# A change to a kernel

A Trainium2 kernel in raw Bass. Each change is traced through the code before it is run; then its result is given, and at the end why.

## The inputs

From the reference program:

~~~python
kernel_name = 'mk_adj_resnorm_d4_adj_r2_c87d3d'
~~~

The reference program's inputs, by name, type and shape:

~~~text
x: float32 [128, 64, 384]
adj: float32 [128, 64, 64]
L0_gnn_Wq: float32 [384, 384]
L0_gnn_Wk: float32 [384, 384]
L0_gnn_Wv: float32 [384, 384]
L0_gnn_bv: float32 [384]
L0_gnn_Wo: float32 [384, 384]
L0_gnn_bo: float32 [384]
L1_gnn_Wq: float32 [384, 384]
L1_gnn_bq: float32 [384]
L1_gnn_Wk: float32 [384, 384]
L1_gnn_bk: float32 [384]
L1_gnn_Wv: float32 [384, 384]
L1_gnn_bv: float32 [384]
L1_gnn_beta: float32 []
L2_gnn_Wl: float32 [2, 384, 384]
L2_gnn_bl: float32 [2, 384]
L2_gnn_Ws: float32 [2, 384, 384]
L2_gnn_bs: float32 [2, 384]
L2_gnn_Wr: float32 [2, 384, 384]
L2_gnn_br: float32 [2, 384]
L2_gnn_ln_w: float32 [2, 384]
L2_gnn_ln_b: float32 [2, 384]
L3_gnn_Wq: float32 [384, 384]
L3_gnn_Wk: float32 [384, 384]
L3_gnn_Wv: float32 [384, 384]
L3_gnn_bv: float32 [384]
L3_gnn_Wo: float32 [384, 384]
L3_gnn_bo: float32 [384]
~~~

## The kernel

This version passes the check below. Parts that the changes do not touch are left out, as marked.

~~~python
from contextlib import ExitStack
import concourse.bass as bass
from concourse import mybir
F32 = mybir.dt.float32
F32R = mybir.dt.float32r
ALU = mybir.AluOpType
ACT = mybir.ActivationFunctionType
AX = mybir.AxisListType
P = 128
NODES = 64
D = 384
KT = D // P
# ... lines 13 to 15 left out
UNITS = 4
# ... lines 17 to 22 left out
def counted(value):
    return not isinstance(value, int) or value > 0
def inside(index, count):
    return not isinstance(index, int) or 0 <= index < count
def over_groups(eng, groups, group):
    pairs = groups // 2
    for par in range(2):
        group(par, 0, par)
    with eng.Fori(1, pairs - 1) as pair:
        for par in range(2):
            group(pair * 2 + par, pair, par)
    for par in range(2):
        group(groups - 2 + par, pairs - 1, par)
class Shared:
    def __init__(self, nc, ctx, first_mats):
# ... lines 38 to 44 left out
        self.epst = sb("epst", [P, 1])
# ... lines 46 to 55 left out
        with nc.Block() as block:
# ... lines 57 to 60 left out
            def _(pool):
# ... lines 62 to 64 left out
                nc.gpsimd.memset(self.epst[:, :], LN_EPS).then_inc(c_const, 1)
                nc.gpsimd.memset(self.epsi[:, :], LN_EPS_INNER).then_inc(c_const, 1)
                pool.wait_ge(c_const, 5)
                nc.gpsimd.affine_select(out=self.ident[:, :], in_=self.ones[:, :], compare_op=ALU.is_equal, fill=0.0,
# ... lines 69 to 82 left out
    def load(self, sp, mats, free=None):
# ... lines 84 to 88 left out
class Pass:
# ... lines 90 to 93 left out
    def ps(self, name, shape):
# ... lines 95 to 98 left out
def attention_pass(nc, tag, src, dst, adj, weights, scale, transposed, wo, bv, bo, beta, edge_factor, groups,
                   shared, next_mats):
    units = groups * UNITS
# ... lines 102 to 105 left out
    src_u = src.rearrange("(i u p) d -> i u p d", u=UNITS, p=P)
    dst_u = dst.rearrange("(i u p) d -> i u p d", u=UNITS, p=P)
    with ExitStack() as ctx:
# ... lines 109 to 111 left out
        mhalf, epst = shared.mhalf, shared.epst
# ... lines 113 to 130 left out
        oT = [a.sb(f"oT{b}", [P, 2, KT, P], F32R) for b in range(2)] if wo else None
        scaled = None if wo else [a.sb(f"scaled{b}", [P, D]) for b in range(2)]
        xr = [a.sb(f"xr{b}", [P, D]) for b in range(2)]
# ... lines 134 to 136 left out
        ps_s = a.ps("ps_s", [P, 2 * 512])
        logits = ps_s[:, 8:8 + HEADS * HEAD_STEP].rearrange("p (h x) -> p h x", x=HEAD_STEP)
        ps_t = a.ps("ps_t", [P, 2 * 512])
        ps_o = a.ps("ps_o", [P, 512])
        ps_y = a.ps("ps_y", [P, 512])
        ps_p = [a.ps(f"ps_p{b}", [P, 512]) for b in range(2)]
# ... lines 143 to 148 left out
        s_xr = [a.sem(f"s_xr{b}") for b in range(2)]
# ... lines 150 to 156 left out
        dve_m0, dve_rinv, dve_res, dve_bn, dve_mv, dve_y = (
            a.sem(x) for x in ("dve_m0", "dve_rinv", "dve_res", "dve_bn", "dve_mv", "dve_y"))
        pool_sub, pool_p, pool_ve, pool_rs, pool_v, pool_xr, pool_res = (
            a.sem(x) for x in ("pool_sub", "pool_p", "pool_ve", "pool_rs", "pool_v", "pool_xr", "pool_res"))
# ... lines 161 to 165 left out
        def exists(i, pos):
            return inside(i + (2 if AHEAD[pos][0] == "x" else 1), groups)
# ... lines 168 to 178 left out
        def _(sp):
# ... lines 180 to 182 left out
                heads = bv.rearrange("(a h o d) -> a h o d", a=1, o=2, d=32)[:, :, odd, :]
                sp.dma_start(bvs[64 * odd:64 * odd + 64, :, 32 * odd:32 * odd + 32],
                             heads.to_broadcast([64, PAIRS, 32])).then_inc(s_small, 16)
            if bo is not None:
                sp.dma_start(bos[:, :], bo.rearrange("(a d) -> a d", a=1).to_broadcast([P, D])).then_inc(s_small, 16)
            for j, b in enumerate(row_bias_cols or ()):
                sp.dma_start(qkb[:, j, :], b.rearrange("(t p) -> p t", p=P),
                             allow_slow_non_contiguous=True).then_inc(s_small, 16)
            if beta is not None:
                sp.dma_start(betas[:, :], beta.to_broadcast([P, 1])).then_inc(s_small, 16)
            sp.dma_start(edge[0][:, :, :], adj_g[0]).then_inc(s_edge[0], 16)
# ... lines 194 to 199 stand in the diff
                    sp.dma_start(dst_u[i, s], yo[s % 2][:, :]).then_inc(s_out[s % 2], 16)
            def group(i, pair, par):
                for s in range(UNITS):
                    n = i * UNITS + s
                    if s == 0 and inside(i + 1, groups):
                        if counted((i - 1) * UNITS + UNITS):
                            sp.wait_ge(dve_sc, (i - 1) * UNITS + UNITS)
                        sp.dma_start(edge[1 - par][:, :, :], adj_g[i + 1]).then_inc(s_edge[1 - par], 16)
# ... lines 208 to 221 stand in the diff
                sp.wait_ge(s_out[b], 16 * (units // 2))
        @block.gpsimd
        def _(pool):
            def rstd(n, b):
                if inside(n, units):
                    pool.wait_ge(dve_mv, n + 1)
                    nc.gpsimd.tensor_tensor(ln[b][:, 8:9], ln[b][:, 7:8], epst[:, :], ALU.add).then_inc(pool_ve, 1)
                    pool.wait_ge(pool_ve, n + 1)
                    nc.gpsimd.tensor_tensor(ln[b][:, 9:10], ln[b][:, 8:9], mhalf[:, :], ALU.pow).then_inc(pool_rs, 1)
            def value_bias(n, par, s):
                pool.wait_ge(act_v, n + 1)
# ... lines 233 to 235 left out
            def output_bias(n, count, b):
                if not inside(n, units) or bo is None:
                    return
                pool.wait_ge(s_xr[b], 16 * (count + 1))
                nc.gpsimd.tensor_tensor(xr[b][:, :], xr[b][:, :], bos[:, :], ALU.add).then_inc(pool_xr, 1)
            def add_rows(n, count, b):
                if not inside(n, units):
                    return
                pool.wait_ge(s_xr[b], 16 * (count + 1))
                pool.wait_ge(dve_o, n + 1)
                if counted(n - 1):
                    pool.wait_ge(dve_y, n - 1)
                nc.gpsimd.tensor_tensor(res[b][:, :], scaled[b][:, :], xr[b][:, :], ALU.add).then_inc(pool_res, 1)
            pool.wait_ge(s_small, 16 * n_small)
# ... lines 250 to 256 stand in the diff
                    nc.gpsimd.tensor_tensor(pr[b][:, :, :], sc[b][:, :, :],
                                            st[b][:, 0, :].unsqueeze(2).to_broadcast([P, HEADS, NODES]),
# ... lines 259 to 276 stand in the diff
            if transposed:
                for m in range(NM):
                    pe.wait_ge(s_raw[m], loaded[m])
                    for t in range(KT):
                        step = m * KT + t
                        if counted(step - 3):
                            pe.wait_ge(dve_w, step - 3)
                        for o in range(KT):
                            last = nc.tensor.transpose(ps_w[step % 4][:, o * P:(o + 1) * P],
                                                       raw[m][:, o, t * P:(t + 1) * P], ident[:, :])
                        last.then_inc(pe_w, 1)
            def rows_T(g, t, bank):
                for u in range(UNITS):
                    last = nc.tensor.transpose(bank[:, u * P:(u + 1) * P], xa[:, u, t * P:(t + 1) * P], ident[:, :])
                last.then_inc(pe_x, 1)
            def ahead(i, par, pos):
# ... lines 293 to 299 left out
                elif kind == "v":
# ... lines 301 to 306 left out
                if kind == "x":
                    pe.wait_ge(s_xa, 16 * (i + 3))
                    rows_T(i + 2, o, bank)
# ... lines 310 to 312 left out
                rows = xT[1 - par]
                if kind == "v":
                    for c, (l, r) in enumerate(SPLIT):
                        for t in range(KT):
                            last = nc.tensor.matmul(bank[:, :D], rows[:, l, t, o * P:(o + 1) * P], W[2][:, r, t, :],
                                                    start=c + t == 0, stop=c == 2 and t == KT - 1)
                else:
                    m = "qk".index(kind)
                    for c, (l, r) in enumerate(SPLIT):
                        for t in range(KT):
                            last = nc.tensor.matmul(bank[:, :], W[m][:, l, t, o * P:(o + 1) * P], rows[:, r, t, :],
                                                    start=c + t == 0, stop=c == 2 and t == KT - 1)
                last.then_inc(pe_p, 1)
            def scores_may(n, i, s):
                if not inside(n, units):
# ... lines 328 to 342 left out
            def probs_T(n, b):
                if not inside(n, units):
                    return
                pe.wait_ge(pool_p if wo else act_e, n + 1)
                for h in range(PAIRS):
                    if h in (0, 4):
                        if counted(2 * n - 1 + (h == 4)):
                            pe.wait_ge(act_pT, 2 * n - 1 + (h == 4))
                    last = nc.tensor.transpose(ps_t[:, h * P:(h + 1) * P], pr[b][:, 2 * h:2 * h + 2, :], ident[:, :])
                    if h in (3, 5):
                        last.then_inc(pe_t, 1)
            def values(n, par, s):
                if not inside(n, units):
                    return
                pe.wait_ge(act_pT, 2 * (n + 1))
                pe.wait_ge(pool_v, n + 1)
                if wo:
                    if counted(n):
                        pe.wait_ge(act_o, n)
                if counted(n):
                    pe.wait_ge(dve_o, n)
                for t in range(KT):
                    for r in range(2):
                        for g in range(GPU):
                            if not wo:
                                h = 2 * t + r
                                last = nc.tensor.matmul(ps_o[g * NODES:(g + 1) * NODES, h * 64:(h + 1) * 64],
                                                        pT[s % 2][:, KT * r + t, g * NODES:(g + 1) * NODES],
                                                        v2[par][:, GPU * s + g, h, :], start=True, stop=True)
                                continue
                            last = nc.tensor.matmul(ps_o[64 * r:64 * r + 64, t * P + g * NODES:t * P + (g + 1) * NODES],
                                                    v2[par][:, GPU * s + g, 2 * t + r, :],
                                                    pT[s % 2][:, KT * r + t, g * NODES:(g + 1) * NODES],
                                                    start=True, stop=True)
                last.then_inc(pe_o, 1)
            def output(n, b):
                if not inside(n, units) or not wo:
                    return
                pe.wait_ge(act_o, n + 1)
                if counted(n):
                    pe.wait_ge(dve_res, n)
                pe.wait_ge(dve_o, n + 1)
                for c, (l, r) in enumerate(SPLIT):
                    for t in range(KT):
                        last = nc.tensor.matmul(ps_y[:, :D], oT[b][:, l, t, :], W[3][:, r, t, :],
                                                start=c + t == 0, stop=c == 2 and t == KT - 1)
                last.then_inc(pe_y, 1)
            pe.wait_ge(s_xa, 16)
            pe.wait_ge(dve_w, steps)
            for t in range(KT):
                if t == 2:
                    pe.wait_ge(dve_x, 1)
                rows_T(0, t, bank_of(1, t - 3))
            for pos in range(len(AHEAD)):
                ahead(-1, 1, pos)
            def fill(i, par, s, c):
                for pos in BETWEEN[s][c]:
                    ahead(i, par, pos)
# ... lines 401 to 424 stand in the diff
        def _(act):
            for step in range(steps):
                m, t = divmod(step, KT)
                if transposed:
                    act.wait_ge(pe_w, step + 1)
                    nc.scalar.activation(W[m][:, 0, t, :], ps_w[step % 4][:, :D], ACT.Copy).then_inc(act_w, 1)
                else:
                    act.wait_ge(s_raw[m], loaded[m])
                    nc.scalar.activation(W[m][:, 0, t, :], raw[m][:, t, :], ACT.Copy).then_inc(act_w, 1)
            if row_bias_cols:
                act.wait_ge(s_small, 16 * n_small)
                act.wait_ge(dve_kb, 2)
            def rows_T(g, gpar, t, bank):
                act.wait_ge(pe_x, KT * g + t + 1)
                nc.scalar.activation(xT[gpar][:, 0, t, :], bank[:, :], ACT.Copy).then_inc(act_x, 1)
            def taken(g, gpar, idx, bank):
                act.wait_ge(pe_p, 10 * g + idx + 1)
                if idx < 6:
                    m, o = divmod(idx, 3)
                    if inside(g - 2, groups):
# ... lines 445 to 470 left out
            def ahead(i, par, pos):
                if exists(i, pos):
                    kind, o = AHEAD[pos]
                    if kind == "x":
                        rows_T(i + 2, par, o, bank_of(par, pos))
                    else:
                        taken(i + 1, 1 - par, {"q": 0, "k": 3, "v": 6}[kind] + o, bank_of(par, pos))
            def fill(i, par, s, c):
                for pos in BETWEEN[s][c]:
                    ahead(i, par, pos)
            for t in range(KT):
                rows_T(0, 0, t, bank_of(1, t - 3))
            for pos in range(len(AHEAD)):
                ahead(-1, 1, pos)
            def probs_T(n, b):
                if not inside(n, units):
                    return
                for half, (lo, hi) in enumerate(((0, 4), (4, 6))):
                    act.wait_ge(pe_t, 2 * n + half + 1)
                    if counted(n - 1):
                        act.wait_ge(pe_o, n - 1)
                    nc.scalar.activation(pT[b][:, lo:hi, :], ps_t[:, lo * P:hi * P].rearrange("p (h q) -> p h q", q=P),
                                         ACT.Copy).then_inc(act_pT, 1)
            def exp(n, b):
                act.wait_ge(pool_sub, n + 1)
                nc.scalar.activation(pr[b][:, :, :], pr[b][:, :, :], ACT.Exp).then_inc(act_e, 1)
            def values(n, b):
                if not inside(n, units) or not wo:
                    return
                act.wait_ge(pe_o, n + 1)
                if counted(n - 1):
                    act.wait_ge(pe_y, n - 1)
                if counted(n - 1):
                    act.wait_ge(dve_o, n - 1)
                nc.scalar.activation(oT[b][:, 0, :, :], ps_o[:, :D].rearrange("p (t q) -> p t q", q=P),
                                     ACT.Copy).then_inc(act_o, 1)
# ... lines 507 to 528 stand in the diff
        def _(dve):
            nc.vector.memset(bvs[:, :, :], 0.0).then_inc(c_zero, 1)
            for step in range(steps):
                m, t = divmod(step, KT)
                dve.wait_ge(act_w, step + 1)
                got = ps_w[step % 4][:, :D] if transposed else raw[m][:, t, :]
                nc.vector.tensor_tensor(W[m][:, 1, t, :], got, W[m][:, 0, t, :].bitcast(F32),
                                        ALU.subtract).then_inc(dve_w, 1)
            def rows_T(g, gpar, t, bank):
                dve.wait_ge(act_x, KT * g + t + 1)
                nc.vector.tensor_tensor(xT[gpar][:, 1, t, :], bank[:, :], xT[gpar][:, 0, t, :].bitcast(F32),
                                        ALU.subtract).then_inc(dve_x, 1)
            def fill(i, par, s):
                for chunk in BETWEEN[s]:
                    for pos in chunk:
                        kind, t = AHEAD[pos]
                        if kind == "x" and exists(i, pos):
                            rows_T(i + 2, par, t, bank_of(par, pos))
            def edges(g, pair, gpar):
                if not inside(g, groups):
                    return
                dve.wait_ge(s_edge[gpar], 16 * (pair + 1))
# ... lines 551 to 558 left out
            def softmax_max(n, par, s):
# ... lines 560 to 569 left out
                if counted(n - 1):
                    dve.wait_ge(pool_p if wo else pool_sub, n - 1)
                nc.vector.tensor_reduce(st[b][:, 0, :], sc[b][:, :, :], AX.X, ALU.max).then_inc(dve_mx, 1)
                if wo:
                    nc.vector.tensor_reduce(st[b][:, 1, :], sc[b][:, :, :], AX.X, ALU.min).then_inc(dve_mn, 1)
            def softmax_sum(n, s):
# ... lines 576 to 578 left out
                if wo:
# ... lines 580 to 593 left out
            def low_part(n, b):
                if not inside(n, units):
                    return
                if not wo:
                    dve.wait_ge(pe_o, n + 1)
                    dve.wait_ge(dve_rinv, n + 1)
                    if counted(n - 1):
                        dve.wait_ge(pool_res, n - 1)
                    heads = scaled[b][:, :].rearrange("p (h d) -> p h d", h=HEADS)
                    rinv = st[b][:, 5, :].unsqueeze(2).to_broadcast([P, HEADS, D // HEADS])
                    nc.vector.tensor_tensor(heads, ps_o[:, :D].rearrange("p (h d) -> p h d", h=HEADS), rinv,
                                            ALU.mult).then_inc(dve_o, 1)
                    return
                dve.wait_ge(act_o, n + 1)
                nc.vector.tensor_tensor(oT[b][:, 1, :, :], ps_o[:, :D].rearrange("p (t q) -> p t q", q=P),
                                        oT[b][:, 0, :, :].bitcast(F32), ALU.subtract).then_inc(dve_o, 1)
            def residual(n, count, b):
                if not inside(n, units):
                    return
                if wo:
                    dve.wait_ge(pe_y, n + 1)
                    dve.wait_ge(pool_xr, n + 1)
                    nc.vector.tensor_tensor(res[b][:, :], ps_y[:, :D], xr[b][:, :], ALU.add).then_inc(dve_res, 1)
                    dve.wait_ge(dve_res, n + 1)
                else:
                    dve.wait_ge(pool_res, n + 1)
                nc.vector.bn_stats(ln[b][:, 0:6], res[b][:, :]).then_inc(dve_bn, 1)
                dve.wait_ge(s_small, 16)
                dve.wait_ge(dve_bn, n + 1)
                nc.vector.bn_aggr(ln[b][:, 6:8], ln[b][:, 0:6]).then_inc(dve_mv, 1)
            def normed(n, count, b):
                if not inside(n, units):
                    return
                dve.wait_ge(pool_rs, n + 1)
                dve.wait_ge(dve_mv, n + 1)
                if counted(16 * count):
                    dve.wait_ge(s_out[b], 16 * count)
                nc.vector.tensor_scalar(yo[b][:, :], res[b][:, :], ln[b][:, 6:7], ln[b][:, 9:10], ALU.subtract,
                                        ALU.mult).then_inc(dve_y, 1)
# ... lines 633 to 635 left out
                for j in range(2):
                    nc.vector.tensor_scalar(kbm[:, j, :], qkb[:, 1, :], even_odd[:, j:j + 1], 0.0, ALU.mult, ALU.add).then_inc(dve_kb, 1)
            for t in range(KT):
                rows_T(0, 0, t, bank_of(1, t - 3))
            edges(0, 0, 0)
            fill(-1, 1, 0)
            fill(-1, 1, 1)
            fill(-1, 1, 2)
            fill(-1, 1, 3)
            ni = [0]
            def group(i, pair, par):
# ... lines 647 to 664 stand in the diff
    nc.all_engine_barrier()
def digcn_pass(nc, tag, src, dst, adj, mats, row_biases, ln_scale, ln_shift, residual_src, groups, shared,
               next_mats):
    units = groups * UNITS
    LEFT, RIGHT, SELF = range(3)
    src_g = src.rearrange("(i u p) d -> i p u d", u=UNITS, p=P)
    adj_g = adj.rearrange("(i u p) k -> i p u k", u=UNITS, p=P)
    dst_u = dst.rearrange("(i u p) d -> i u p d", u=UNITS, p=P)
    ends = residual_src is not None
    if ends:
        res_u = residual_src.rearrange("(i u p) d -> i u p d", u=UNITS, p=P)
    with ExitStack() as ctx:
# ... lines 677 to 679 left out
        mhalf, minus, epst, epsi = shared.mhalf, shared.minus, shared.epst, shared.epsi
# ... lines 681 to 687 left out
        after = a.sb("after", [P, P])
        before = a.sb("before", [P, P])
# ... lines 690 to 710 left out
        xr = [a.sb(f"xr{b}", [P, D]) for b in range(2)]
        c3 = [a.sb(f"c3{b}", [P, D]) for b in range(2)]
        yo = [a.sb(f"yo{b}", [P, D]) for b in range(2)]
        ps_h = [a.ps(f"ps_h{m}", [P, 512]) for m in range(3)]
        ps_c = a.ps("ps_c", [P, 512])
        ps_u = a.ps("ps_u", [P, 512])
        ps_a = a.ps("ps_a", [P, 512])
        ps_x = [a.ps(f"ps_x{b}", [P, 512]) for b in range(2)]
# ... lines 719 to 721 left out
        s_xr = [a.sem(f"s_xr{b}") for b in range(2)]
# ... lines 723 to 731 left out
        dve_c, dve_bn, dve_mv, dve_g, dve_o, dve_r, dve_bn2, dve_mv2 = (
            a.sem(x) for x in ("dve_c", "dve_bn", "dve_mv", "dve_g", "dve_o", "dve_r", "dve_bn2", "dve_mv2"))
        pool_x, pool_h, pool_d, pool_pick, pool_a, pool_ve, pool_rs, pool_ve2, pool_rs2 = (
            a.sem(x) for x in ("pool_x", "pool_h", "pool_d", "pool_pick", "pool_a", "pool_ve", "pool_rs", "pool_ve2", "pool_rs2"))
# ... lines 736 to 742 left out
        @block.sync
        def _(sp):
            sp.dma_start(xa[:, :, :], src_g[0]).then_inc(s_xa, 16)
            sp.dma_start(edge[0][:, :, :], adj_g[0]).then_inc(s_edge[0], 16)
            for row in (0, 32):
                sp.dma_start(brow[row:row + 1, :], row_biases[SELF]).then_inc(s_small, 16)
            for m in (LEFT, RIGHT):
                sp.dma_start(sides[:, m, :], row_biases[m].to_broadcast([P, D])).then_inc(s_small, 16)
            sp.dma_start(gain[:, :], ln_scale.to_broadcast([P, D])).then_inc(s_small, 16)
            sp.dma_start(shift[:, :], ln_shift.to_broadcast([P, D])).then_inc(s_small, 16)
# ... lines 753 to 758 stand in the diff
                    sp.dma_start(dst_u[i, s], yo[s % 2][:, :]).then_inc(s_out[s % 2], 16)
            def group(i, pair, par):
                for s in range(UNITS):
                    n = i * UNITS + s
                    if s == 1 and inside(i + 1, groups):
                        if counted(i):
                            sp.wait_ge(pool_d, i)
                        sp.dma_start(edge[1 - par][:, :, :], adj_g[i + 1]).then_inc(s_edge[1 - par], 16)
                    if s == 1 and inside(i + 2, groups):
# ... lines 768 to 781 stand in the diff
                sp.wait_ge(s_out[b], 16 * (units // 2))
        @block.gpsimd
        def _(pool):
            nc.gpsimd.affine_select(out=after[:, :], in_=ones[:, :], compare_op=ALU.is_gt, fill=0.0,
                                    base=0, pattern=[[-1, P]], channel_multiplier=1).then_inc(c_mask, 1)
            nc.gpsimd.affine_select(out=before[:, :], in_=ones[:, :], compare_op=ALU.is_gt, fill=0.0,
                                    base=0, pattern=[[1, P]], channel_multiplier=-1).then_inc(c_mask, 1)
            nc.gpsimd.tensor_tensor(same[:, :], ident[:, 0:NODES], ident[:, NODES:P], ALU.add).then_inc(c_mask, 1)
            def attention(g, gpar, step):
                if not inside(g, groups):
# ... lines 792 to 798 left out
                elif step == 2:
# ... lines 800 to 813 left out
            def rstd(n, b, eps, at, ready, ve, rs):
                if inside(n, units):
                    pool.wait_ge(ready, n + 1)
                    if ends:
                        nc.gpsimd.tensor_tensor(ln[b][:, at + 4:at + 5], ln[b][:, at:at + 1], minus[:, :], ALU.mult).then_inc(ve, 1)
                    nc.gpsimd.tensor_tensor(ln[b][:, at + 2:at + 3], ln[b][:, at + 1:at + 2], eps[:, :], ALU.add).then_inc(ve, 1)
                    pool.wait_ge(ve, (n + 1) * (2 if ends else 1))
                    nc.gpsimd.tensor_tensor(ln[b][:, at + 3:at + 4], ln[b][:, at + 2:at + 3], mhalf[:, :], ALU.pow).then_inc(rs, 1)
                    if ends:
                        pool.wait_ge(rs, 2 * n + 1)
                        nc.gpsimd.tensor_tensor(ln[b][:, at + 4:at + 5], ln[b][:, at + 4:at + 5], ln[b][:, at + 3:at + 4],
                                                ALU.mult).then_inc(rs, 1)
            def rows_low(g, gpar, tiles=range(KT)):
                if not inside(g, groups):
                    return
                for t in tiles:
                    pool.wait_ge(act_x, KT * g + t + 1)
                    nc.gpsimd.tensor_tensor(hT[gpar][:, 1, t, :], hF[gpar][:, t, :], hT[gpar][:, 0, t, :].bitcast(F32),
                                            ALU.subtract).then_inc(pool_x, 1)
            def left_right(n, b, m):
                pool.wait_ge(act_h, 3 * n + m + 1)
                nc.gpsimd.tensor_tensor(hp[b][:, m, 1, :], hf[b][:, m, :], hp[b][:, m, 0, :].bitcast(F32),
                                        ALU.subtract).then_inc(pool_h, 1)
            rows_low(0, 0)
            for step in range(1, 4):
                attention(0, 0, step)
            def group(i, pair, par):
                pi[0] = pair
# ... lines 842 to 858 stand in the diff
        def _(pe):
            for m in range(3):
                pe.wait_ge(s_raw[m], loaded[m])
                for t in range(KT):
                    step = m * KT + t
                    if counted(step - 3):
                        pe.wait_ge(dve_w, step - 3)
                    for o in range(KT):
                        last = nc.tensor.transpose(ps_w[step % 4][:, o * P:(o + 1) * P],
                                                   raw[m][:, o, t * P:(t + 1) * P], ident[:, :])
                    last.then_inc(pe_w, 1)
            def rows_T(g, gpar, tiles=range(KT)):
                if not inside(g, groups):
                    return
                pe.wait_ge(s_xa, 16 * (g + 1))
                for t in tiles:
                    if counted(KT * g + t - 1):
                        pe.wait_ge(act_x, KT * g + t - 1)
                    for u in range(UNITS):
                        last = nc.tensor.transpose(ps_x[(gpar + t) % 2][:, u * P:(u + 1) * P],
                                                   xa[:, u, t * P:(t + 1) * P], ident[:, :])
                    last.then_inc(pe_x, 1)
            def products(g, gpar):
                if not inside(g, groups):
# ... lines 883 to 893 left out
            def attention_T(g):
                if not inside(g, groups):
# ... lines 896 to 919 left out
            def context(n, gpar, s):
                if not inside(n, units):
# ... lines 922 to 935 left out
            rows_T(0, 0)
            products(0, 0)
            pe.wait_ge(c_zero, zeros)
            attention_T(0)
            pe.wait_ge(c_row, rows_ready)
            def group(i, pair, par):
                for s in range(UNITS):
                    n = i * UNITS + s
                    if s:
                        ppar, ps, ga[0] = par, s - 1, 2 * (i + 1)
# ... lines 946 to 953 stand in the diff
                        attention_T(i + 1)
                    if s == 0:
                        rows_T(i + 1, 1 - par, (1,))
# ... lines 957 to 962 stand in the diff
        @block.scalar
        def _(act):
            for step in range(steps):
                m, t = divmod(step, KT)
                act.wait_ge(pe_w, step + 1)
                nc.scalar.activation(W[m][:, 0, t, :], ps_w[step % 4][:, :D], ACT.Copy).then_inc(act_w, 1)
            act.wait_ge(s_small, 16 * n_small)
            act.wait_ge(c_zero, zeros)
            nc.scalar.activation(bias[0:1, :], brow[0:1, :], ACT.Copy).then_inc(c_row, 1)
            nc.scalar.activation(bround[32:33, :], brow[32:33, :], ACT.Copy).then_inc(act_w, 1)
            def rows_T(g, gpar, tiles=range(KT)):
                if not inside(g, groups):
                    return
                for t in tiles:
                    act.wait_ge(pe_x, KT * g + t + 1)
                    bank = ps_x[(gpar + t) % 2]
                    nc.scalar.activation(hF[gpar][:, t, :], bank[:, :], ACT.Copy).then_inc(act_f, 1)
                    nc.scalar.activation(hT[gpar][:, 0, t, :], bank[:, :], ACT.Copy).then_inc(act_x, 1)
            def attention(g, gpar, step):
                if not inside(g, groups):
# ... lines 983 to 997 left out
            def relu(n, count, b):
                if inside(n, units) and not ends:
                    act.wait_ge(dve_o, n + 1)
                    if counted(16 * count):
                        act.wait_ge(s_out[b], 16 * count)
                    nc.scalar.activation(yo[b][:, :], c2[b][:, :], ACT.Relu).then_inc(act_y, 1)
            def standardise(n, b):
                if inside(n, units) and ends:
# ... lines 1006 to 1010 left out
            def normed(n, count, b):
                if inside(n, units) and ends:
                    act.wait_ge(pool_rs2, 2 * (n + 1))
                    if counted(16 * count):
                        act.wait_ge(s_out[b], 16 * count)
                    nc.scalar.activation(yo[b][:, :], c3[b][:, :], ACT.Identity, bias=ln[b][:, 21:22],
                                         scale=ln[b][:, 20:21]).then_inc(act_y, 1)
            rows_T(0, 0)
            for step in range(1, 3):
                attention(0, 0, step)
            def group(i, pair, par):
# ... lines 1022 to 1032 stand in the diff
                    standardise(n - 1, 1 - b)
                    relu(n - 2, pair * 4 + 2 * par + s // 2 - 1, b)
                    act.wait_ge(pe_h, 3 * n + 3)
                    act.wait_ge(dve_dg, i + 1)
# ... lines 1037 to 1049 stand in the diff
            nc.vector.memset(wide[:, :, :], 0.0).then_inc(c_zero, 1)
            for step in range(steps):
                m, t = divmod(step, KT)
                dve.wait_ge(act_w, step + 1)
                nc.vector.tensor_tensor(W[m][:, 1, t, :], ps_w[step % 4][:, :D], W[m][:, 0, t, :].bitcast(F32),
                                        ALU.subtract).then_inc(dve_w, 1)
            dve.wait_ge(act_w, steps + 1)
            dve.wait_ge(s_small, 16 * n_small)
            nc.vector.tensor_tensor(bias[32:33, :], brow[32:33, :], bround[32:33, :].bitcast(F32),
                                    ALU.subtract).then_inc(c_row, 1)
            dve.wait_ge(c_mask, masks)
            def attention(g, gpar, step):
                if not inside(g, groups):
# ... lines 1063 to 1071 left out
                elif step == 1:
                    dve.wait_ge(act_e, g + 1)
                    nc.vector.tensor_reduce(st[:, 1, :], u2[:, :, :], AX.X, ALU.add).then_inc(dve_sum, 1)
                elif step == 2:
# ... lines 1076 to 1092 left out
                elif step == 3:
# ... lines 1094 to 1109 left out
            def context(n, b):
                if not inside(n, units):
# ... lines 1112 to 1114 left out
                if ends:
# ... lines 1116 to 1123 left out
            def inner_norm(n, count, b):
                if not inside(n, units):
                    return
                if ends:
# ... lines 1128 to 1132 left out
                    dve.wait_ge(s_xr[b], 16 * (count + 1))
                    if counted(n - 1):
                        dve.wait_ge(act_y, n - 1)
                    nc.vector.scalar_tensor_tensor(out=c3[b][:, :], in0=c2[b][:, :], scalar=0.0, in1=xr[b][:, :],
                                                   op0=ALU.max, op1=ALU.add).then_inc(dve_r, 1)
                    dve.wait_ge(dve_r, n + 1)
# ... lines 1139 to 1141 left out
                    nc.vector.bn_aggr(ln[b][:, 17:19], ln[b][:, 11:17]).then_inc(dve_mv2, 1)
# ... lines 1143 to 1152 left out
            for step in range(5):
                attention(0, 0, step)
            def group(i, pair, par):
                for s in range(UNITS):
                    n, b = i * UNITS + s, s % 2
                    left_right(n, b, LEFT)
                    context(n - 1, 1 - b)
                    if s == 2:
                        attention(i + 1, 1 - par, 1)
                    left_right(n, b, RIGHT)
# ... lines 1163 to 1175 stand in the diff
def graph_layers(nc, ins, out):
    def flat(name):
        return ins[name].rearrange("b n d -> (b n) d")
    x, adj = flat("x"), flat("adj")
    groups = x.shape[0] // ROWS
    kept = [nc.dram_tensor(f"rows{k}", (x.shape[0], D), F32, kind="Internal").ap() for k in range(4)]
    y = out.rearrange("b n d -> (b n) d")
    l0, l1, l2, l3 = (lambda k, layer=layer: ins[f"L{layer}_gnn_{k}"] for layer in range(4))
    w0 = [l0(k) for k in ("Wq", "Wk", "Wv", "Wo")]
    w1 = [l1(k) for k in ("Wq", "Wk", "Wv")]
    w2 = [[l2(m)[k] for m in ("Wl", "Wr", "Ws")] for k in range(2)]
# ... lines 1187 to 1220 left out
~~~

## The check

Each version is built for the chip and then run in the instruction-level simulator with its race detector on. The run must end, and the outputs must be finite and agree with the reference within bounds. A version can fail by a data race, a semaphore race, a deadlock, NaN or inf, wrong values, a read of memory that it has not written, or a refusal by the build. The simulator fills memory that was never written with NaN and refuses most reads of bytes that still belong to an earlier tile.

## Change 1, to the kernel above

~~~diff
--- before.py
+++ after.py
@@ -194,6 +194,11 @@
             sp.wait_ge(pe_x, KT)
             sp.dma_start(xa[:, :, :], src_g[1]).then_inc(s_xa, 16)
             shared.load(sp, next_mats, lambda m: sp.wait_ge(dve_w, KT * min(m + 1, NM)))
+            def rows(n, i, s):
+                if inside(n, units):
+                    if counted(n - 1):
+                        sp.wait_ge(dve_res if wo else pool_res, n - 1)
+                    sp.dma_start(xr[s % 2][:, :], src_u[i, s]).then_inc(s_xr[s % 2], 16)
             def store(n, i, s):
                 if inside(n, units):
                     sp.wait_ge(dve_y, n + 1)
@@ -208,14 +213,11 @@
                     if s == 0 and inside(i + 2, groups):
                         sp.wait_ge(pe_x, KT * (i + 2))
                         sp.dma_start(xa[:, :, :], src_g[i + 2]).then_inc(s_xa, 16)
-                    if counted(n - 1):
-                        sp.wait_ge(dve_res if wo else pool_res, n - 1)
-                    sp.dma_start(xr[s % 2][:, :], src_u[i, s]).then_inc(s_xr[s % 2], 16)
-                    if s >= 2:
-                        store(n - 2, i, s - 2)
-                    else:
-                        store(n - 2, i - 1, s + 2)
+                    rows(n - 1, *((i, s - 1) if s else (i - 1, UNITS - 1)))
+                    store(n - 3, *((i, s - 3) if s == 3 else (i - 1, s + 1)))
             over_groups(sp, groups, group)
+            rows(units - 1, groups - 1, 3)
+            store(units - 3, groups - 1, 1)
             store(units - 2, groups - 1, 2)
             store(units - 1, groups - 1, 3)
             for b in range(2):
@@ -250,7 +252,7 @@
             def group(i, pair, par):
                 for s in range(UNITS):
                     n, b = i * UNITS + s, s % 2
-                    rstd(n - 2, b)
+                    rstd(n - 3, 1 - b)
                     pool.wait_ge(dve_mx, n + 1)
                     if counted(2 * (n - 1)):
                         pool.wait_ge(pe_t, 2 * (n - 1))
@@ -259,18 +261,20 @@
                                             ALU.subtract).then_inc(pool_sub, 1)
                     value_bias(n, par, s)
                     if not wo:
-                        add_rows(n - 1, pair * 4 + 2 * par + (s - 1) // 2, (s - 1) % 2)
+                        add_rows(n - 2, pair * 4 + 2 * par + s // 2 - 1, b)
                         continue
-                    output_bias(n - 1, pair * 4 + 2 * par + (s - 1) // 2, (s - 1) % 2)
+                    output_bias(n - 2, pair * 4 + 2 * par + s // 2 - 1, b)
                     pool.wait_ge(dve_rinv, n + 1)
                     nc.gpsimd.tensor_tensor(pr[b][:, :, :], pr[b][:, :, :],
                                             st[b][:, 5, :].unsqueeze(2).to_broadcast([P, HEADS, NODES]),
                                             ALU.mult).then_inc(pool_p, 1)
             over_groups(pool, groups, group)
-            output_bias(units - 1, units // 2 - 1, 1)
-            if not wo:
-                add_rows(units - 1, units // 2 - 1, 1)
-            rstd(units - 2, 0)
+            for n in (units - 2, units - 1):
+                if wo:
+                    output_bias(n, n // 2, n % 2)
+                else:
+                    add_rows(n, n // 2, n % 2)
+                rstd(n - 1, 1 - n % 2)
             rstd(units - 1, 1)
         @block.tensor
         def _(pe):
@@ -401,24 +405,23 @@
             def group(i, pair, par):
                 for s in range(UNITS):
                     n = i * UNITS + s
-                    ppar, ps = (par, s - 1) if s else (1 - par, UNITS - 1)
+                    ppar, ps = (par, s - 2) if s >= 2 else (1 - par, s + 2)
                     scores(n, par, s)
+                    values(n - 2, ppar, ps)
                     fill(i, par, s, 0)
-                    probs_T(n - 1, ps % 2)
+                    probs_T(n - 1, 1 - s % 2)
                     fill(i, par, s, 1)
-                    values(n - 1, ppar, ps)
-                    if wo:
-                        fill(i, par, s, 2)
                     if s < UNITS - 1:
                         scores_may(n + 1, i, s + 1)
                     else:
                         scores_may(n + 1, i + 1, 0)
-                    if not wo:
-                        fill(i, par, s, 2)
-                    output(n - 1, ps % 2)
+                    output(n - 2, ps % 2)
+                    fill(i, par, s, 2)
             scores_may(0, 0, 0)
             over_groups(pe, groups, group)
+            values(units - 2, 1, UNITS - 2)
             probs_T(units - 1, 1)
+            output(units - 2, 0)
             values(units - 1, 1, UNITS - 1)
             output(units - 1, 1)
         @block.scalar
@@ -507,22 +510,18 @@
             def group(i, pair, par):
                 for s in range(UNITS):
                     n = i * UNITS + s
+                    values(n - 2, s % 2)
                     fill(i, par, s, 0)
                     probs_T(n - 1, (s - 1) % 2)
                     if s < 2:
                         fill(i, par, s, 1)
-                        values(n - 1, (s - 1) % 2)
                         exp(n, s % 2)
-                    elif s == 2:
-                        exp(n, s % 2)
-                        fill(i, par, s, 1)
-                        values(n - 1, (s - 1) % 2)
                     else:
                         exp(n, s % 2)
-                        values(n - 1, (s - 1) % 2)
                         fill(i, par, s, 1)
                     fill(i, par, s, 2)
             over_groups(act, groups, group)
+            values(units - 2, 0)
             probs_T(units - 1, 1)
             values(units - 1, 1)
         @block.vector
@@ -647,18 +646,20 @@
                 ni[0] = i
                 for s in range(UNITS):
                     n = i * UNITS + s
-                    count = pair * 4 + 2 * par + s // 2 - 1
-                    residual(n - 2, count, s % 2)
+                    count = pair * 4 + 2 * par + (s - 3) // 2
+                    residual(n - 3, count, 1 - s % 2)
                     softmax_max(n, par, s)
-                    normed(n - 2, count, s % 2)
+                    low_part(n - 2, s % 2)
+                    normed(n - 3, count, 1 - s % 2)
                     if s == 2:
                         edges(i + 1, pair + (1 if par else 0), 1 - par)
-                    low_part(n - 1, (s - 1) % 2)
                     softmax_sum(n, s)
                     fill(i, par, s)
             over_groups(dve, groups, group)
-            low_part(units - 1, 1)
-            for n in (units - 2, units - 1):
+            low_part(units - 2, 0)
+            for n in (units - 3, units - 2, units - 1):
+                if n == units - 1:
+                    low_part(n, 1)
                 residual(n, n // 2, n % 2)
                 normed(n, n // 2, n % 2)
     nc.clear_and_free_semaphores(a.sems)
@@ -753,6 +754,11 @@
             sp.wait_ge(pe_x, KT)
             sp.dma_start(xa[:, :, :], src_g[1]).then_inc(s_xa, 16)
             shared.load(sp, next_mats, lambda m: sp.wait_ge(dve_w, KT * min(m + 1, 3)))
+            def rows(n, i, s):
+                if inside(n, units):
+                    if counted(n - 1):
+                        sp.wait_ge(dve_r, n - 1)
+                    sp.dma_start(xr[s % 2][:, :], res_u[i, s]).then_inc(s_xr[s % 2], 16)
             def store(n, i, s):
                 if inside(n, units):
                     sp.wait_ge(act_y, n + 1)
@@ -768,14 +774,12 @@
                         sp.wait_ge(pe_x, KT * (i + 2))
                         sp.dma_start(xa[:, :, :], src_g[i + 2]).then_inc(s_xa, 16)
                     if ends:
-                        if counted(n - 1):
-                            sp.wait_ge(dve_r, n - 1)
-                        sp.dma_start(xr[s % 2][:, :], res_u[i, s]).then_inc(s_xr[s % 2], 16)
-                    if s >= 2:
-                        store(n - 2, i, s - 2)
-                    else:
-                        store(n - 2, i - 1, s + 2)
+                        rows(n - 1, *((i, s - 1) if s else (i - 1, UNITS - 1)))
+                    store(n - 3, *((i, s - 3) if s == 3 else (i - 1, s + 1)))
             over_groups(sp, groups, group)
+            if ends:
+                rows(units - 1, groups - 1, 3)
+            store(units - 3, groups - 1, 1)
             store(units - 2, groups - 1, 2)
             store(units - 1, groups - 1, 3)
             for b in range(2):
@@ -842,17 +846,20 @@
                 for s in range(UNITS):
                     n = i * UNITS + s
                     if ends:
-                        rstd(n - 2, s % 2, epst, 17, dve_mv2, pool_ve2, pool_rs2)
+                        rstd(n - 3, 1 - s % 2, epst, 17, dve_mv2, pool_ve2, pool_rs2)
                     left_right(n, s % 2, LEFT)
+                    if s == 0:
+                        rows_low(i + 1, 1 - par, (0,))
                     rstd(n - 1, (s - 1) % 2, epsi, 6, dve_mv, pool_ve, pool_rs)
                     left_right(n, s % 2, RIGHT)
                     if s < 2:
-                        rows_low(i + 1, 1 - par, ((0, 1), (2,))[s])
+                        rows_low(i + 1, 1 - par, (s + 1,))
                     for step in ((), (), (1, 2), (3,))[s]:
                         attention(i + 1, 1 - par, step)
             over_groups(pool, groups, group)
             rstd(units - 1, 1, epsi, 6, dve_mv, pool_ve, pool_rs)
             if ends:
+                rstd(units - 3, 1, epst, 17, dve_mv2, pool_ve2, pool_rs2)
                 rstd(units - 2, 0, epst, 17, dve_mv2, pool_ve2, pool_rs2)
                 rstd(units - 1, 1, epst, 17, dve_mv2, pool_ve2, pool_rs2)
         @block.tensor
@@ -946,8 +953,8 @@
                     else:
                         ppar, ps, ga[0] = 1 - par, UNITS - 1, 2 * i
                     project(n, i, par, s, LEFT)
-                    if s < 2:
-                        rows_T(i + 1, 1 - par, (2 * s,))
+                    if s == 0:
+                        rows_T(i + 1, 1 - par, (0,))
                     context(n - 1, ppar, ps)
                     project(n, i, par, s, RIGHT)
                     if s == 3:
@@ -957,6 +964,8 @@
                     if s == 1:
                         products(i + 1, 1 - par)
                     project(n, i, par, s, SELF)
+                    if s == 0:
+                        rows_T(i + 1, 1 - par, (2,))
             over_groups(pe, groups, group)
             ga[0] = 2 * groups
             context(units - 1, 1, UNITS - 1)
@@ -1022,11 +1031,11 @@
                 for s in range(UNITS):
                     n, b = i * UNITS + s, s % 2
                     left_right(n, b, LEFT)
-                    if s < 2:
-                        rows_T(i + 1, 1 - par, (2 * s,))
+                    if s == 0:
+                        rows_T(i + 1, 1 - par, (0,))
                     if s == 2:
                         attention(i + 1, 1 - par, 1)
-                    normed(n - 2, pair * 4 + 2 * par + s // 2 - 1, b)
+                    normed(n - 3, pair * 4 + 2 * par + (s - 3) // 2, 1 - b)
                     left_right(n, b, RIGHT)
                     if s == 0:
                         rows_T(i + 1, 1 - par, (1,))
@@ -1037,13 +1046,16 @@
                     if counted(n - 1):
                         act.wait_ge(dve_c, n - 1)
                     nc.scalar.activation(hs[b][:, :], ps_h[SELF][:, :D], ACT.Copy, scale=diag[par][:, s:s + 1]).then_inc(act_h, 1)
+                    if s == 0:
+                        rows_T(i + 1, 1 - par, (2,))
                     if s == 3:
                         attention(i + 1, 1 - par, 2)
             over_groups(act, groups, group)
             standardise(units - 1, 1)
             for n in (units - 2, units - 1):
                 relu(n, units // 2 - 1, n % 2)
-                normed(n, units // 2 - 1, n % 2)
+            for n in (units - 3, units - 2, units - 1):
+                normed(n, n // 2, n % 2)
         @block.vector
         def _(dve):
             nc.vector.memset(bias[:, :].bitcast(F32), 0.0).then_inc(c_zero, 1)
@@ -1163,13 +1175,18 @@
                     if s == 3:
                         attention(i + 1, 1 - par, 3)
                         attention(i + 1, 1 - par, 4)
-                    inner_norm(n - 1, pair * 4 + 2 * par + (s + 1) // 2 - 1, 1 - b)
+                    if ends:
+                        inner_norm(n - 2, pair * 4 + 2 * par + s // 2 - 1, b)
+                    else:
+                        inner_norm(n - 1, pair * 4 + 2 * par + (s + 1) // 2 - 1, 1 - b)
                     if s == 1:
                         attention(i + 1, 1 - par, 0)
                     if s == 2:
                         attention(i + 1, 1 - par, 2)
             over_groups(dve, groups, group)
             context(units - 1, 1)
+            if ends:
+                inner_norm(units - 2, units // 2 - 1, 0)
             inner_norm(units - 1, units // 2 - 1, 1)
     nc.clear_and_free_semaphores(a.sems)
     nc.all_engine_barrier()
~~~

### Trace

**Step 1. The hunks, in order.**
- Attention SP: the `xr` load moves into `rows(n)` and runs one unit later, the store becomes `n - 3`, and the tail gains one of each. It touches `xr`, `yo`, `s_xr`, `s_out`, `dve_res`/`pool_res`, `dve_y`.
- Attention Pool: `rstd(n - 3, 1 - b)`; `add_rows`/`output_bias` at `n - 2`; a new tail loop. It touches `ln`, `res`, `xr`, `pool_rs`, `pool_res`, `pool_xr`.
- Attention PE: `values(n - 2)` comes right after `scores`, then `output(n - 2)`, then fill chunk 2; new tail. It touches `ps_o`, `ps_y`, `pT`, `v2`, `oT`.
- - Attention ACT: `values(n-2)` first in each step.
- Attention DVE: `residual(n - 3)`, `low_part(n - 2)`, `normed(n - 3)`, and a tail with `low_part(units - 1)` inside the loop.
- Digcn SP: `rows(n - 1)`, `store(n - 3)`, tail.
- Digcn Pool: outer `rstd` at `n - 3`, `rows_low` tiles spread out.
- Digcn PE and ACT: tile 2 of `rows_T` moves from s=1 to the end of s=0; `normed(n - 3)`.
- Digcn DVE: `inner_norm(n - 2)` when `ends`.

**Step 2. SP indices and `xr` reuse.** At i=0, s=0, `rows(-1, -1, 3)` is dropped by `inside`. At s=1, `rows(0, 0, 0)` loads `xr[0]`. At n=3, `rows(2, 0, 2)` waits for `dve_res` or `pool_res` to reach 1, which is unit 0's last use of `xr[0]`. In the middle, i=2, s=0, `rows(7, 1, 3)` loads slot 1 after res count 6, and unit 5 was the earlier user. The store at s=0 is `store(4i-3, i-1, 1)`, and at s=3 `store(4i, i, 0)`; both agree with the flat unit number. The tail adds row `units-1` and stores `units-3`, `units-2`, `units-1`, so each unit is stored once.

**Step 3. Count arguments.** For unit m, `s_xr[b]` must reach `16*(m//2 + 1)`. Pool passes `pair*4 + 2*par + s//2 - 1` for m=n-2, which equals (n-2)//2. DVE passes `(s - 3)//2` for m=n-3: s=0 gives -2, and n//2 - 2 = (n-3)//2 for n divisible by 4. At s=1 it gives -1, at s=2 -1, at s=3 0; each equals (n-3)//2. The parity `1 - s % 2` is right for n-3.

**Step 4. Steady state with `wo`.** Is there a cycle at step n? PE issues `values(n-2)`, which needs `act_pT` 2(n-1) from ACT step n-1, `act_o` n-2 and `dve_o` n-2 from step n-1. ACT `values(n-2)` begins ACT step n and needs `pe_o` n-1. DVE runs `residual(n-3)`, which needs `pe_y` n-2 from PE step n-1 and `pool_xr` n-2 from Pool step n-1. It then runs `low_part(n-2)`, which needs `act_o` n-1. PE `output(n-2)` needs `dve_o` n-1 and `dve_res` n-2, both available by that point. No printed edge points to a later step.

**Step 5. Steady state without `wo`.** `low_part(n-2)` reads `st[b][:, 5, :]` before `softmax_sum(n)` on the same engine. It waits for `pool_res` n-3, from `add_rows(n-4)`, before rewriting `scaled[b]`. `add_rows(n-2)` waits for `dve_y` n-3, so `normed(n-4)` has left `res[b]`. `rstd(n-3)` at Pool step n needs `dve_mv` n-2 from the residual at the head of DVE step n, whose `pool_res` n-2 came at Pool step n-1. The loop body advances.

**Step 6. `v2` reuse.** The values of group i-1's last two units are now read in PE steps 4i and 4i+1. Could `taken` overwrite `v2` too early, or wait for `pe_o` too soon? The deciding lines of `taken`, with `AHEAD` and `BETWEEN`, are left out. This point stays open and carries little weight.

**Step 7. Tail with `wo`.** Pool runs `output_bias(units-2)`, `rstd(units-3)`, `output_bias(units-1)`, `rstd(units-2)`, `rstd(units-1)`. `output_bias` waits only on `s_xr`. The load of row `units-1` waits for `dve_res` units-2, which DVE's `residual(units-3)` gives. So Pool reaches `rstd(units-2)`, and DVE passes `normed(units-2)`. This tail drains.

**Step 8. Tail without `wo`.** Do the same orders drain when Pool runs `add_rows`? Take units = 16 as an example.
Pool after the loop: `add_rows(14)`, `rstd(13)`, `add_rows(15)`, `rstd(14)`, `rstd(15)`.
DVE after the loop: `low_part(14)`, `residual(13)`, `normed(13)`, `residual(14)`, `normed(14)`, `low_part(15)`, `residual(15)`, `normed(15)`.
- `add_rows(14)` waits for `dve_o` 15, given by `low_part(14)`. It passes.
- `residual(13)` waits for `pool_res` 14, from `add_rows(13)` in the last loop step. `rstd(13)` then raises `pool_rs` to 14 and `normed(13)` passes.
- `residual(14)` waits for `pool_res` 15 and passes.
- `normed(14)` has `dve.wait_ge(pool_rs, n + 1)`, that is 15. The fifteenth increment comes from `rstd(14)`.
- Pool stands before it at `add_rows(15)`, with `pool.wait_ge(dve_o, n + 1)`, that is 16. `dve_o` rises once per `low_part`, and the sixteenth is `low_part(15)`, guarded by `if n == units - 1:` and so behind `normed(14)` on DVE.

DVE waits for Pool's `rstd(units-2)`, and Pool waits for DVE's `low_part(units-1)`. Each queue is in order, and the printed code holds no other increment of `pool_rs` or `dve_o`. This is a closed cycle.

**Step 9. Is that path used?** `w1 = [l1(k) for k in ("Wq", "Wk", "Wv")]` names no Wo for layer 1, while `w0` has four. The call lines are left out, but `scaled = None if wo` and the non-`wo` branches exist for such a pass. The removed tail had DVE run `low_part(units - 1, 1)` before every residual, so Pool's `add_rows(units-1)` could finish before `rstd`; the new order removes that.

**Step 10. Digcn, briefly.** `inner_norm(n-2)` at DVE step n raises `dve_mv2` to n-1, and Pool's outer `rstd(n-3)` needs n-2, so it passes. The inner `rstd(n-1)` depends on `context(n-1)`, earlier in the same DVE step. Tile 2 of `rows_T` keeps the order 0, 1, 2 on PE, ACT and Pool. Pool's tail runs inner `rstd(units-1)` after `context(units-1)`, which DVE issues before both tail norms. No cycle shows in the printed lines.

**Step 11. Weighing.** The steady state shows no unordered access in the printed lines, and new operands keep their engines and memories. The certain fault is the drain of the attention pass without an output projection: Pool and DVE block each other on every schedule. The forecast is a hang there, with the omitted `v2` waits as the lesser uncertainty.

Verdict before the run: it deadlocks (chance of passing: 4 in 100).

### Result

The version deadlocked.

~~~text
DeadlockException: Deadlock detected!
simulate(): machine quiescent with 5 timeline(s) still parked — deadlock:
  Core 0: PL waits for DVE, DVE waits for PL.
  The program has branches, so an instruction said to be still to come may never run.
  Core 0: PL is stuck at I-5236 (EventSemaphore, just before kernel.py:250): l1_dve_o (Sem141) is 63 and must be >= 64. DVE I-8492 (TensorTensor, kernel.py:603) would add 1, but comes 3 instructions after I-8487, where DVE is stuck.
  Core 0: DVE is stuck at I-8487 (EventSemaphore, just before kernel.py:630): l1_pool_rs (Sem151) is 62 and must be >= 63. PL I-5241 (TensorTensor, kernel.py:232) would add 1, but comes 3 instructions after I-5236, where PL is stuck; 1 more instruction would add to it.
  Core 0: ACT is stuck at I-8508 (EventSemaphore, just after kernel.py:495): barrier_Pool_Activation_PE_DVE_SP_release (Sem97) is 0 and must be >= 1. PL I-8517 (EventSemaphore, just before kernel.py:665) would add 4, but comes 9 instructions after I-5236, where PL is stuck; 7 more instructions would add to it.
  Core 0: SP is stuck at I-4855 (DMACopy, kernel.py:205): l1_dve_y (Sem147) is 62 and must be >= 63. DVE I-8488 (TensorScalarPtr, kernel.py:630) would add 1, but comes 1 instruction after I-8487, where DVE is stuck; 1 more instruction would add to it.
  ... the rest is left out
~~~

## Trying a fix

Step 8 found this cycle. With 64 units, PL's wait for `l1_dve_o` 64 is `add_rows(63)`, and DVE's wait for `l1_pool_rs` 63 is `normed(62)`. The repair must issue `low_part(63)` before `normed(62)`, yet after `residual(61)`, for which the `wo` pass's `output(62)` waits.

~~~diff
--- before.py
+++ after.py
@@ -659,6 +659,6 @@
             low_part(units - 2, 0)
             for n in (units - 3, units - 2, units - 1):
-                if n == units - 1:
-                    low_part(n, 1)
+                if n == units - 2:
+                    low_part(n + 1, 1)
                 residual(n, n // 2, n % 2)
                 normed(n, n // 2, n % 2)
~~~

`low_part(63)` needs `pe_o` 64 and `pool_res` 62, both reachable before `normed(62)`. It frees `add_rows(63)`, then `rstd(62)`. With `wo`, `residual(61)` still comes first, so `output(62)` and `values(63)` can run. Each semaphore keeps its total count and no buffer is added. The main risk is a second fault in the graph passes, such as a wait on a left-out line of the deferred `inner_norm`. That leaves moderate doubt. Chance of passing: 85 in 100.

The patched version passed the check.

The run confirms that the patch cures the cycle; the patched version was not run on a chip. Vector gives up `residual(62)` and `normed(62)` ahead of `low_part(63)`, and so ahead of unit 63's values. The sentence above the patch that the repair "must issue `low_part(63)` before `normed(62)`" is too strong: in Pool's tail, `rstd(n - 1, 1 - n % 2)` before `add_rows(n, n // 2, n % 2)` would break the cycle too; no run tried that.

## Why change 1 failed

The rule comes from the code and the message: each queue stops at its unmet wait, and each missing increment stands behind the other's wait. Before the change, vector's tail issued its last `low_part` ahead of every tail `residual` and `normed`, so Pool's last `add_rows` needed nothing that stood behind a wait for an `rstd` that Pool issues after it. A chip would hang too (not run): the debugging page of the Trainium skill lists unsatisfiable semaphore waits as a cause of hangs.

The trace in hindsight. Step 8 decided it: its example of 16 units stops at the same places in the drain as the run. Step 9 inferred from `w1` that a pass without Wo is used, with the call lines left out; the `l1_` names in the message settle that. Step 7's reading that the drain with `wo` empties is supported only in part by the patched version, which has the same Pool tail but a different vector tail. Step 6 rested on left-out lines and left the `v2` reuse open; the patched version, which differs only in the vector tail, shows that the check finds no fault there.

To carry over. When a software pipeline is deepened by one stage and its drain is rewritten, write out each engine's tail calls in order for the last three units, once per mode such as with and without `wo`, and check that no wait leads back to itself through the increments it needs and the waits queued before them, over however many engines.
